# Transformer block with causal rotary attention and a gated feed-forward

A Trainium2 kernel in Tile, and a series of changes to it. Each change is traced through the code, then its result is given.

`batches` walks over batches, head groups and six steps per group. Each `one_step` emits the score, softmax and value work of attention, then a share of a cost-weighted list (`run_list`) holding the projections, output blocks and feed-forward of neighbouring batches. Matmuls and transposes run on `pe` into PSUM; `act` and `dve` evacuate it and, with `pool`, normalise, and `sp` moves data between HBM and SBUF. The wrapper `InOrder` keeps the instructions issued through it in program order on each engine, while tile dependencies and the slot count of each tag order the engines against each other. If the feed-forward weights survive a float32r copy unchanged, the exact arm splits activations into high and low float32r parts; otherwise the other arm uses fp32 matmuls for the feed-forward.

## The inputs

The reference program's inputs, by name, type and shape:

~~~text
L0_attn_hidden_states: float32 [16, 512, 512]
L0_attn_Wq: float32 [512, 512]
L0_attn_bq: float32 [512]
L0_attn_Wk: float32 [512, 512]
L0_attn_bk: float32 [512]
L0_attn_Wv: float32 [512, 512]
L0_attn_bv: float32 [512]
L0_attn_Wo: float32 [512, 512]
L0_attn_bo: float32 [512]
L0_ffn_gate_w: float32 [1408, 512]
L0_ffn_up_w: float32 [1408, 512]
L0_ffn_down_w: float32 [512, 1408]
L0_ffn_gate_s: float32 [1408]
L0_ffn_up_s: float32 [1408]
L0_ffn_down_s: float32 [512]
~~~

## The kernel

This version passes the check below.

~~~python
from collections import defaultdict
from contextlib import ExitStack
import concourse.bass as bass
import concourse.tile as tile
from concourse import mybir
from concourse.bass import ts
from concourse.masks import make_identity
from concourse._compat import with_exitstack
FP = mybir.dt.float32
FR = mybir.dt.float32r
AF = mybir.ActivationFunctionType
ALU = mybir.AluOpType
AX = mybir.AxisListType
EPS = 1e-5
BIG = 1e30
P = 128
T = 512
C = 512
DH = 16
H = C // DH
W = DH + 1
NB = T // P
NC = C // P
NG = H // 4
WIDTH = H * W + 32 - W + 1
STEPS = 6
MM = 1.0
TR = 0.15
M1 = 0.27
S_SETS = [[(3, 0, 512)], [(0, 384, 128), (2, 0, 384)], [(1, 0, 256)]]
S_DIAG = [(384, 512), (256, 512), (128, 256)]
ST_SETS = [[(0, 0, 512)], [(3, 0, 128), (1, 128, 384)], [(2, 0, 256)]]
class InOrder:
    def __init__(self, tc, engine):
        self.tc, self.engine = tc, engine
    def __getattr__(self, name):
        f = getattr(self.engine, name)
        def call(*args, **kwargs):
            return self.tc.keep_in_program_order(f(*args, **kwargs))
        return call
class Block:
    def __init__(self, tc, ctx, a):
        self.tc, self.a = tc, a
        nc = self.nc = tc.nc
        self.pe = InOrder(tc, nc.tensor)
        self.dve = InOrder(tc, nc.vector)
        self.act = InOrder(tc, nc.scalar)
        self.pool = InOrder(tc, nc.gpsimd)
        self.sp = InOrder(tc, nc.sync)
        self.B = a["x"].shape[0]
        self.F = a["wd"].shape[0]
        self.NF = self.F // P
        pool = lambda name, **k: ctx.enter_context(tc.tile_pool(name=name, **k))
        self.const = pool("const", bufs=1)
        self.work = pool("work", bufs=2)
        self.small = pool("small", bufs=5)
        self.dram = pool("dram", bufs=1, space=bass.MemoryType.DRAM)
        self.ps_s = pool("ps_s", bufs=1, space=bass.MemoryType.PSUM)
        self.ps_t = pool("ps_t", bufs=1, space=bass.MemoryType.PSUM)
        self.ps_av = pool("ps_av", bufs=1, space=bass.MemoryType.PSUM)
        self.ps_d = pool("ps_d", bufs=3, space=bass.MemoryType.PSUM)
        self.todo = defaultdict(list)
        self.step = 0
        self.exact = False
        for name in "xts xns xnts x1s x2ts ks qs mxs nms pts avs ots ocs rcs wts hts wfs yas xrs pieces".split():
            setattr(self, name, {})
        self.constants()
    def tile(self, shape, tag, bufs=None, pool=None, dtype=FP):
        kw = {} if bufs is None else {"bufs": bufs}
        return (pool or self.work).tile(shape, dtype, tag=tag, name=tag, **kw)
    def psum(self, name):
        return self.ps_d.tile([P, 512], FP, tag="d", name=name)
    def later(self, steps, f, *args):
        self.todo[self.step + steps].append((f, args))
    def constants(self):
        nc, a, con = self.nc, self.a, self.const
        for tb in range(NB):
            self.load_x(0, tb, ("x", "xr")[tb // 2], 2)
        ncol = sum(n for _, n in a["cols"][1])
        cols = con.tile([P, ncol], FP, tag="cols", name="cols")
        self.sp.dma_start(out=cols, in_=a["cols"][0])
        self.col, at = {}, 0
        for name, n in a["cols"][1]:
            self.col[name] = cols[:, at : at + n]
            at += n
        turn = con.tile([P, 2, T], FP, tag="turn", name="turn")
        self.cos, self.sin = turn[:, 0, :], turn[:, 1, :]
        nc.scalar.dma_start(out=turn, in_=a["turn"])
        for half in range(2):
            self.load_w(0, "q", half)
        for tb in range(NB):
            self.load_x(1, tb, "x1", 4)
        for half in range(2):
            self.load_w(0, "k", half)
        self.ident = con.tile([P, P], FP, tag="ident", name="ident")
        make_identity(nc, self.ident)
        self.neghalf = con.tile([P, 1], FP, tag="neghalf", name="neghalf")
        nc.gpsimd.memset(self.neghalf, -0.5)
        self.row = {}
        for name in ("bo", "dscale"):
            self.row[name] = con.tile([P, C], FP, tag=name, name=name)
            nc.scalar.dma_start(out=self.row[name], in_=a[name].partition_broadcast(P))
        self.gh = con.tile([P, self.NF], FP, tag="gh", name="gh")
        self.gu = con.tile([P, self.NF], FP, tag="gu", name="gu")
        self.mask = con.tile([P, 2 * P], FP, tag="mask", name="mask")
        nc.gpsimd.memset(self.mask, 0.0)
        for i in range(2):
            m = self.mask[:, ts(i, P)]
            nc.gpsimd.affine_select(
                out=m, in_=m, compare_op=ALU.is_ge, fill=-BIG, base=0, pattern=[[-1, P]], channel_multiplier=1
            )
        self.v17 = []
        for i in range(2):
            t = con.tile([P, NB, WIDTH], FP, tag=f"v17_{i}", name=f"v17_{i}")
            nc.gpsimd.memset(t, 0.0)
            nc.gpsimd.memset(t[:, :, DH : H * W : W], 1.0)
            self.v17.append(t)
        self.one = con.tile([P, P], FR, tag="one", name="one")
        nc.vector.memset(self.one.bitcast(FP), 1.0)
        self.qd, self.kd, self.od, self.rd = [], [], [], []
        for par in range(2):
            for c in range(NC):
                self.qd.append(self.dram.tile([P, 2, T], FP, tag=f"qd{par}{c}", name="qd"))
                self.kd.append(self.dram.tile([2, P, T], FP, tag=f"kd{par}{c}", name="kd"))
                self.od.append(self.dram.tile([8 * 32, T], FP, tag=f"od{par}{c}", name="od"))
                self.rd.append(self.dram.tile([8, T], FP, tag=f"rd{par}{c}", name="rd"))
        self.wgs = self.dram.tile([self.NF, P, 2, NC, P], FP, tag="wgs", name="wgs")
        self.wds = self.dram.tile([self.F, C], FP, tag="wds", name="wds")
        self.wd = con.tile([P, self.NF, C], FR, tag="wd", name="wd")
        self.xn1 = self.dram.tile([P, NC, T], FP, tag="xn1", name="xn1")
        self.odd = con.tile([P, 2 * self.NF], FP, tag="odd", name="odd")
        self.flag = con.tile([1, 1], mybir.dt.int32, tag="flag", name="flag")
        self.ones = con.tile([P, 1], FP, tag="ones", name="ones")
        nc.vector.memset(self.ones, 1.0)
    def load_checks(self):
        a, n = self.a, 2 * NC * P
        ht = self.tile([P, self.NF, T], "ht", bufs=1).rearrange("p f t -> p (f t)")
        xl = self.tile([P, NC, T], "xntfl", bufs=1).rearrange("p c t -> p (c t)")
        places = [ht[:, ts(i, n)] for i in range(self.NF * T // n)] + [xl[:, ts(i, n)] for i in range(NC * T // n)]
        small = [tag for tag, k in (("oc", 4), ("q2", 3), ("kh", 3), ("kl", 3)) for _ in range(k)]
        self.wgu0, self.wd0 = [], []
        def load(f):
            w = places.pop() if 3 <= f < self.NF - 1 else self.tile([P, n], "wf", bufs=3)
            self.sp.dma_start(out=w, in_=a["wgu"][f].rearrange("p w c j -> p (w c j)"))
            self.wgu0.append(w)
        for f in range(self.NF - 1):
            load(f)
        for f in range(self.NF):
            tag = small.pop()
            w = self.tile([P, C], tag, bufs=4 if tag == "oc" else 3)
            self.sp.dma_start(out=w, in_=a["wd"][ts(f, P), :])
            self.wd0.append(w)
        self.load_last = lambda: load(self.NF - 1)
    def check_weights(self):
        def check(i, w, r):
            self.act.copy(r, w)
            self.dve.scalar_tensor_tensor(w, w, 1.0, r, ALU.mult, ALU.not_equal, accum_out=self.odd[:, i : i + 1])
        def gate_up(f):
            if f == 1:
                self.load_last()
            w = self.wgu0[f]
            check(f, w, self.tile(list(w.shape), "pt", bufs=4, dtype=FR))
        def down(f):
            check(self.NF + f, self.wd0[f], self.wd[:, f, :])
        def total():
            n = self.small.tile([P, 1], FP, tag="ln_ve", name="odd_sum")
            self.dve.reduce_sum(out=n, in_=self.odd, axis=AX.X)
            p = self.psum("pm")
            self.pe.matmul(p[0:1, 0:1], n, self.ones, start=True, stop=True)
            self.dve.tensor_copy(self.flag, p[0:1, 0:1])
        return [lambda f=f, g=g: g(f) for g in (gate_up, down) for f in range(self.NF)] + [total]
    def load_x(self, b, tb, tag="x", bufs=2):
        t = self.tile([P, C], tag, bufs=bufs)
        self.sp.dma_start(out=t, in_=self.a["x"][b, ts(tb, P), :])
        self.xts[b, tb] = t
    def load_w(self, b, name, half):
        t = self.tile([P, NC, C // 2] if name in "qk" else [P, NC // 2, C], "w", bufs=4)
        self.sp.dma_start(out=t, in_=self.a["w" + name][half])
        self.wts[b, name, half] = t
    def load_xn1(self):
        t = self.xnts["a", 1] = self.tile([P, NC, T], "xnta", bufs=1)
        self.sp.dma_start(out=t, in_=self.xn1)
    def stats(self, src):
        st = self.small.tile([P, 6], FP, tag="ln_st", name="ln_st")
        mv = self.small.tile([P, 2], FP, tag="ln_mv", name="ln_mv")
        ve = self.small.tile([P, 1], FP, tag="ln_ve", name="ln_ve")
        rstd = self.small.tile([P, 1], FP, tag="ln_rstd", name="ln_rstd")
        shift = self.small.tile([P, 1], FP, tag="ln_sh", name="ln_sh")
        self.dve.bn_stats(out=st, in_=src)
        self.dve.bn_aggr(out=mv, in_=st)
        self.dve.tensor_scalar_add(ve, mv[:, 1:2], EPS)
        self.pool.tensor_tensor(rstd, ve, self.neghalf, ALU.pow)
        self.pool.tensor_scalar(shift, mv[:, 0:1], rstd, -1.0, ALU.mult, ALU.mult)
        return rstd, shift
    def scaled(self, out, src, mr):
        self.act.activation(out, src, AF.Identity, bias=mr[1], scale=mr[0])
    def turn(self, tiles, key, tb, to, big):
        st = {}
        def go(c):
            if c == 0:
                st["p"] = self.psum("px")
            self.pe.transpose(st["p"][:, ts(c, P)], tiles[key, tb][:, ts(c, P)], self.ident)
            if c == NC - 1:
                del tiles[key, tb]
                p = st["p"].rearrange("p (c t) -> p c t", c=NC)
                if big == "xntf" and self.exact:
                    if tb == 0:
                        to[key] = [self.tile([P, NC, T], big + i, bufs=1, dtype=FR) for i in ("", "l")]
                    hi, lo = (t[:, :, ts(tb, P)] for t in to[key])
                    self.act.copy(hi, p)
                    self.dve.tensor_tensor(lo, p, hi, ALU.subtract)
                    return
                if tb == 0:
                    to[key] = self.tile([P, self.NF if big == "ht" else NC, T], big, bufs=1)[:, 0:NC, :]
                self.act.copy(to[key][:, :, ts(tb, P)], p)
        return [(TR, lambda c=c: go(c)) for c in range(NC)]
    def product(self, name, n, lhs, rhs, tail, cost=MM):
        st = {}
        def go(i):
            if i == 0:
                st["p"] = self.psum(name)
            self.pe.matmul(st["p"], lhs(i), rhs(i), start=(i == 0), stop=(i == n - 1))
            if i == n - 1:
                tail(st["p"])
        return [(cost, lambda i=i: go(i)) for i in range(n)]
    def norm_1(self, b, tb):
        xt = self.xts.pop((b, tb))
        mr = self.stats(xt)
        def rest():
            xn = self.tile([P, C], "xn", bufs=2)
            self.scaled(xn, xt, mr)
            self.xns[("a", b), tb] = xn
            if tb + 2 < NB:
                self.load_x(b, tb + 2)
        return rest
    def v_block(self, b, tb):
        def tail(p):
            self.act.copy(
                self.v17[b % 2][:, tb, 0 : H * W].rearrange("p (h w) -> p h w", w=W)[:, :, 0:DH],
                p.rearrange("p (h d) -> p h d", d=DH),
            )
        return self.product("pv", NC, lambda c: self.xnts["a", b][:, c, ts(tb, P)], lambda c: self.wts[b, "v", c // 2][:, c % 2, :], tail)
    def fold_bias(self):
        bo = self.row["bo"]
        def tail(p):
            self.dve.tensor_tensor(bo, p, bo, ALU.add)
        return self.product(
            "po",
            NC,
            lambda c: self.col["bv"][:, c : c + 1].to_broadcast([P, P]),
            lambda c: self.wts[-1, "o", c // 2][:, c % 2, :],
            tail,
        )
    def qk_block(self, b, name, c):
        bias = self.col["b" + name]
        st = {}
        def tail(p):
            ya = st["a"] = self.tile([P, T], "ya", bufs=1)
            ys = st["s"] = self.tile([P, T], "ys", bufs=1)
            for h in range(2):
                i, o = slice(64 * h, 64 * h + 64), slice(64 - 64 * h, 128 - 64 * h)
                self.act.activation(ys[o, :], p[i, :], AF.Identity, bias=bias[i, c : c + 1])
            self.dve.scalar_tensor_tensor(ya, p, bias[:, c : c + 1], self.cos, ALU.add, ALU.mult)
            self.pool.tensor_tensor(ys, ys, self.sin, ALU.mult)
        def rest():
            ya, ys = st["a"], st["s"]
            self.dve.tensor_tensor(ya, ya, ys, ALU.add)
            hi, lo = st["y"] = [self.tile([P, T], n, bufs=2, dtype=FR) for n in ("yh", "yl")]
            self.act.copy(hi, ya)
            self.pool.tensor_tensor(lo, ya, hi, ALU.subtract)
        def store():
            i = (b % 2) * NC + c
            for part, y in enumerate(st["y"]):
                if name == "q":
                    d = self.qd[i][:, part, :].rearrange("(h r) t -> h r t", r=DH)
                else:
                    d = self.kd[i][part].rearrange("(h r) t -> h r t", r=DH)
                for h in range(2):
                    self.sp.dma_start(out=d[:, 8 * h : 8 * h + 8, :], in_=y[64 * h : 64 * h + 64, :].bitcast(FP))
        return self.product(
            "p" + name, NC, lambda i: self.wts[b, name, c // 2][:, i, ts(c % 2, P)], lambda i: self.xnts["a", b][:, i, :], tail
        ), rest, store
    def o_block(self, b, tb):
        st = {}
        def tail(p):
            x1 = st["x1"] = self.tile([P, C], "x1", bufs=4)
            self.dve.tensor_tensor(x1, p, self.row["bo"], ALU.add)
            st["mr"] = self.stats(x1)
        def rest_1():
            x1 = self.x1s[b, tb] = st["x1"]
            self.scaled(x1, x1, st["mr"])
            self.pool.tensor_tensor(x1, x1, self.xrs.pop((b, tb)), ALU.add)
            if tb + 2 < NB:
                self.load_xr(b, tb + 2)
        def rest_2():
            st["mr"] = self.stats(st["x1"])
        def rest_3():
            xn = self.tile([P, C], "xn", bufs=2)
            self.scaled(xn, st["x1"], st["mr"])
            self.xns[("f", b), tb] = xn
        return self.product(
            "po", NC, lambda c: self.ocs[b, c][:, ts(tb, P)], lambda c: self.wts[b, "o", c // 2][:, c % 2, :], tail
        ), rest_1, rest_2, rest_3
    def load_xr(self, b, tb):
        t = self.tile([P, C], "xr", bufs=2)
        self.sp.dma_start(out=t, in_=self.a["x"][b, ts(tb, P), :])
        self.xrs[b, tb] = t
    def load_wf(self, b, f):
        if self.exact:
            t = self.tile([P, 2, NC, P], "wf", bufs=3, dtype=FR)
            self.sp.dma_start(out=t.bitcast(FP), in_=self.wgs[f])
        else:
            t = self.tile([P, 2, NC, P], "wf", bufs=3)
            self.sp.dma_start(out=t, in_=self.a["wgu"][f])
        self.wfs[b, f] = t
    def gate_up(self, b, f):
        st = {}
        def tail_g(p):
            st["g"] = p
            sg = st["sg"] = self.tile([P, T], "sg", bufs=2)
            self.act.activation(sg, p, AF.Tanh, scale=self.gh[:, f : f + 1])
            self.dve.scalar_tensor_tensor(sg, sg, 1.0, p, ALU.add, ALU.mult)
        def tail_u(p):
            if f == 0:
                self.hts[b] = self.tile([P, self.NF, T], "ht", bufs=1)
            self.dve.scalar_tensor_tensor(self.hts[b][:, f, :], p, self.gu[:, f : f + 1], st["sg"], ALU.mult, ALU.mult)
        if self.exact:
            x = lambda i: self.xnts["f", b][i % 2][:, i // 2, :]
            w = lambda k: (lambda i: self.wfs[b, f][:, k, i // 2, :])
            g = self.product("pg", 2 * NC, w(0), x, tail_g, M1)
            return g + self.product("pu", 2 * NC, w(1), x, tail_u, M1)
        x = lambda c: self.xnts["f", b][:, c, :]
        g = self.product("pg", NC, lambda c: self.wfs[b, f][:, 0, c, :], x, tail_g)
        u = self.product("pu", NC, lambda c: self.wfs[b, f][:, 1, c, :], x, tail_u)
        return g + u
    def down(self, b, tb):
        st = {}
        def tail(p):
            y = st["y"] = self.tile([P, C], "y", bufs=2)
            self.dve.tensor_tensor(y, p, self.row["dscale"], ALU.mult)
            st["mr"] = self.stats(y)
        def rest():
            y = st["y"]
            self.scaled(y, y, st["mr"])
            self.pool.tensor_tensor(y, y, self.x1s.pop((b, tb)), ALU.add)
        def store():
            self.sp.dma_start(out=self.a["out"][b, ts(tb, P), :], in_=st["y"])
        if self.exact:
            return self.product(
                "pd",
                2 * self.NF,
                lambda i: self.pieces[b, tb, i // 8][i % 2][:, i // 2 % 4, :],
                lambda i: self.wd[:, i // 2, :],
                tail,
                M1,
            ), rest, store
        return self.product(
            "pd", self.NF, lambda f: self.hts[b][:, f, ts(tb, P)], lambda f: self.wd[:, f, :], tail
        ), rest, store
    def split(self, b, tb, k):
        n = min(4, self.NF - 4 * k)
        h = self.hts[b][:, 4 * k : 4 * k + n, ts(tb, P)]
        hi, lo = (self.tile([P, 4, P], i, bufs=2, dtype=FR) for i in ("hh", "hl"))
        self.act.copy(hi[:, 0:n, :], h)
        self.pool.tensor_tensor(lo[:, 0:n, :], h, hi[:, 0:n, :], ALU.subtract)
        self.pieces[b, tb, k] = hi, lo
    @staticmethod
    def merge(items, f, after, key=None):
        items.append(("after", after, f, key))
    @staticmethod
    def laid(items):
        out, waiting = [], []
        for item in items:
            if item[0] == "after":
                waiting.append([*item[1:]])
                continue
            if item[0] == "need":
                for w in [w for w in waiting if w[2] == item[1]]:
                    out.append((0, w[1]))
                    waiting.remove(w)
                continue
            out.append(item)
            for w in waiting:
                w[0] -= item[0]
            for w in [w for w in waiting if w[0] <= 0]:
                out.append((0, w[1]))
                waiting.remove(w)
        return out + [(0, w[1]) for w in waiting]
    def dense(self, b):
        L = []
        nxt, old = b + 1 < self.B, b >= 1
        o, bn = b - 1, b + 1
        do = lambda f, *args: L.append((0, lambda: f(*args)))
        def qk(name, c):
            items, rest, store = self.qk_block(bn, name, c)
            L.extend(items)
            self.merge(L, rest, 3)
            self.merge(L, store, 5.5)
        if nxt:
            for tb in range(NB):
                L += self.v_block(bn, tb)
            for c in range(NC):
                if c < 2:
                    do(self.load_w, o, "o", c)
                qk("q", c)
                if c % 2:
                    do(self.load_w, bn, "k", c // 2)
        elif b < self.B:
            L.append((28 * MM, lambda: None))
        if not nxt:
            for half in range(2):
                do(self.load_w, o, "o", half)
        later = []
        if old:
            do(self.load_xr, o, 0)
            do(self.load_xr, o, 1)
            for tb in range(NB):
                items, *rests = self.o_block(o, tb)
                L += items
                for r, k in zip(rests, (3.5, 6.5, 9.5)):
                    if r is rests[2] and tb >= 2:
                        later.append(r)
                    else:
                        self.merge(L, r, k, ("f", tb))
        for c in range(NC):
            if old:
                if c < 2:
                    do(self.load_wf, o, c)
                L.append(("need", ("f", c)))
                L += self.turn(self.xns, ("f", o), c, self.xnts, "xntf")
                if c < 2:
                    self.merge(L, later[c], 5, ("f", c + 2))
            if nxt:
                qk("k", c)
        return L
    def load_group(self, n):
        b, g = divmod(n, NG)
        i, rows = (b % 2) * NC + g // 2, slice(64 * (g % 2), 64 * (g % 2) + 64)
        q = self.tile([P, T], "q2", bufs=3, dtype=FR)
        self.sp.dma_start(out=q.bitcast(FP), in_=self.qd[i][rows, :, :].rearrange("r i t -> (r i) t"))
        ks = []
        for part, tag in enumerate(("kh", "kl")):
            t = self.tile([P, T], tag, bufs=3, dtype=FR)
            k = self.kd[i][part, rows, :].unsqueeze(1).to_broadcast([64, 2, T])
            self.sp.dma_start(out=t.bitcast(FP), in_=k)
            ks.append(t)
        self.qs[n], self.ks[n] = q, ks
    def scores(self, n, m, i):
        third, pair = divmod(i, 2)
        ps = pm = None
        todo = []
        if 0 <= n < self.B * NG:
            ps = self.ps_t.tile([P, 2, T], FP, tag="st", name="st")
            q, ks, mx = self.qs[n], self.ks[n], self.mxs[n]
            for jj in range(2):
                j = 32 * (2 * pair + jj)
                r, r2 = slice(j, j + 32), slice(j, j + 2)
                todo.append([])
                for kb, at, w in ST_SETS[third]:
                    out, x = ps[:, jj, at : at + w], q[r, T - w : T]
                    todo[-1] += [
                        (out, ks[0][r, ts(kb, P)], x, True, False),
                        (out, ks[1][r, ts(kb, P)], x, False, False),
                        (out, self.one[r2, :], mx[r2, T - w : T], False, True),
                    ]
        if 0 <= m < self.B * NG:
            if n < 0 and i % 2:
                pm = self.ps_t.tile([P, 2, T], FP, tag="st", name="st")
            else:
                pm = self.ps_s.tile([P, 2, T], FP, tag="s", name="s")
            q, ks = self.qs[m], self.ks[m]
            for jj in range(2):
                j = 32 * (2 * (1 - pair) + jj)
                r = slice(j, j + 32)
                todo.append([])
                for qb, at, w in S_SETS[third]:
                    out, x = pm[:, jj, at : at + w], q[r, ts(qb, P)]
                    todo[-1] += [(out, x, ks[0][r, 0:w], True, False), (out, x, ks[1][r, 0:w], False, True)]
        for i in range(max((len(t) for t in todo), default=0)):
            for t in todo:
                if i < len(t):
                    out, l, r, first, last = t[i]
                    self.pe.matmul(out, l, r, start=first, stop=last)
        if ps is not None:
            self.weights(n, third, pair, ps)
        if pm is not None:
            self.maxima(m, third, 1 - pair, pm)
    def maxima(self, m, third, pair, s):
        if m not in self.nms:
            self.nms[m] = self.tile([P, 4, NB], "nm", bufs=2)
        nm = self.nms[m]
        blocks = S_SETS[third]
        first, last = S_DIAG[third]
        diag = s[:, :, first:last]
        mask = self.mask[:, 0 : last - first].unsqueeze(1).to_broadcast([P, 2, last - first])
        self.dve.tensor_tensor(diag, diag, mask, ALU.add)
        for qb, at, w in blocks:
            self.dve.tensor_reduce(
                out=nm[:, 2 * pair : 2 * pair + 2, qb], in_=s[:, :, at : at + w], axis=AX.X, op=ALU.max, negate=True
            )
    def turn_maxima(self, m):
        p = self.psum("pm")
        self.pe.transpose(p[0:16, 0:P], self.nms.pop(m).rearrange("p j b -> p (j b)"), self.ident)
        hi, lo = [self.tile([16, P], i, bufs=1, dtype=FR) for i in ("nmh", "nml")]
        self.act.copy(hi, p[0:16, 0:P])
        self.dve.tensor_tensor(lo, p[0:16, 0:P], hi, ALU.subtract)
        mx = self.mxs[m] = self.tile([P, T], "mx", bufs=2, dtype=FR)
        def put():
            for i, t in enumerate((hi, lo)):
                self.sp.dma_start(out=mx[i:P:32, :].bitcast(FP), in_=t.bitcast(FP))
        self.later(1, put)
    def weights(self, n, third, pair, ps):
        pt = self.tile([P, 2, T], "pt", bufs=4)
        w = sum(w for _, _, w in ST_SETS[third])
        self.act.activation(pt[:, :, :w], ps[:, :, :w], AF.Exp, scale=0.25)
        if len(ST_SETS[third]) == 2:
            d = pt[:, :, 0 : 2 * P]
            pat = [[0, 2], [0, 2], [1, P]]
        else:
            d = pt[:, :, 0:P]
            pat = [[0, 2], [1, P]]
        self.pool.affine_select(out=d, in_=d, compare_op=ALU.is_ge, fill=0.0, base=0, pattern=pat, channel_multiplier=-1)
        self.pts[n, third, pair] = pt
    def values(self, n, third):
        b, g = divmod(n, NG)
        if third == 0:
            self.avs[n] = self.ps_av.tile([P, T], FP, tag="av", name="av")
        av = self.avs[n]
        for kb, at, w in ST_SETS[third]:
            for j in range(4):
                h = 4 * g + j
                self.pe.matmul(
                    av[32 * j : 32 * j + 32, T - w : T],
                    self.v17[b % 2][:, kb, h * W : h * W + 32],
                    self.pts[n, third, j // 2][:, j % 2, at : at + w],
                    start=(kb == 0),
                    stop=(third == 2),
                )
        for pair in range(2):
            del self.pts[n, third, pair]
        if third == 2:
            del self.ks[n], self.qs[n], self.mxs[n]
            ot = self.tile([P, T], "ot", bufs=1)
            self.act.copy(ot, self.avs.pop(n))
            i = (b % 2) * NC + g // 2
            self.later(1, lambda: self.sp.dma_start(out=self.od[i][P * (g % 2) : P * (g % 2) + P, :], in_=ot))
            if g % 2:
                self.later(2, self.sums, b, g // 2)
    def sums(self, b, c):
        i = (b % 2) * NC + c
        od = self.od[i].rearrange("(h w) t -> h w t", w=32)
        s = self.tile([P, 32], "sum", bufs=2)
        self.sp.dma_start(out=s, in_=od[:, DH, :].rearrange("h (u t) -> h u t", t=32))
        oc = self.ocs[b, c] = self.tile([P, T], "oc", bufs=4)
        self.sp.dma_start(out=oc, in_=od[:, 0:DH, :])
        self.later(1, self.sums_2, b, c, s)
    def sums_2(self, b, c, s):
        i = (b % 2) * NC + c
        self.dve.reciprocal(s, s)
        self.sp.dma_start(out=self.rd[i].rearrange("h (u t) -> h u t", t=32), in_=s)
        rc = self.tile([P, T], "xr", bufs=2)
        self.sp.dma_start(out=rc, in_=self.rd[i].unsqueeze(1).to_broadcast([8, DH, T]))
        self.later(2, lambda: self.pool.tensor_tensor(self.ocs[b, c], self.ocs[b, c], rc, ALU.mult))
    def run_list(self, L, steps):
        L = self.laid(L)
        total = sum(c for c, _ in L)
        done, i = 0.0, 0
        for s in range(steps):
            goal = total * (s + 1) / steps
            while i < len(L) and (done + L[i][0] / 2 < goal or s == steps - 1):
                L[i][1]()
                done += L[i][0]
                i += 1
            yield
    def ffn_list(self, o, nxt2):
        L = []
        do = lambda f, *args: L.append((0, lambda: f(*args)))
        NK = (self.NF + 3) // 4
        for f in range(self.NF if o is not None else 0):
            if f + 2 < self.NF:
                do(self.load_wf, o, f + 2)
            L += self.gate_up(o, f)
            if self.exact and (f % 4 == 3 or f == self.NF - 1):
                do(self.split, o, 0, f // 4)
            if nxt2 is not None:
                if 3 <= f < 7:
                    do(self.load_w, nxt2, "vq"[(f - 3) // 2], (f - 3) % 2)
                elif 7 <= f < 9:
                    do(self.load_x, nxt2, f - 7)
        if o is None:
            for tb in range(2):
                do(self.load_x, nxt2, tb)
            for k in range(4):
                do(self.load_w, nxt2, "vq"[k // 2], k % 2)
        for tb in range(NB):
            if nxt2 is not None:
                st = {}
                def first(tb=tb, st=st):
                    st["rest"] = self.norm_1(nxt2, tb)
                do(first)
                self.merge(L, lambda st=st: st["rest"](), 4, ("a", tb))
            if o is not None:
                items, rest, store = self.down(o, tb)
                if self.exact and tb + 1 < NB:
                    for k in range(NK):
                        L += items[8 * k : 8 * k + 8]
                        do(self.split, o, tb + 1, k)
                else:
                    L += items
                self.merge(L, rest, 4)
                self.merge(L, store, 8)
            if nxt2 is not None:
                L.append(("need", ("a", tb)))
                L += self.turn(self.xns, ("a", nxt2), tb, self.xnts, "xnta")
        return L
    def one_step(self, work, n, i):
        for f, args in self.todo.pop(self.step, []):
            f(*args)
        third, pair = divmod(i, 2)
        if i == 0 and n + 2 < self.B * NG:
            self.load_group(n + 2)
        self.scores(n, n + 2 if third >= 1 else n + 1, i)
        if i == 2 and 0 <= n + 1 < self.B * NG:
            self.turn_maxima(n + 1)
        for t, at in ((0, 3), (1, 5), (2, 7)):
            k, j = divmod(at, STEPS)
            if j == i and 0 <= n - k < self.B * NG:
                self.values(n - k, t)
        next(work, None)
        self.step += 1
    def front(self):
        nc = self.nc
        self.load_checks()
        checks = self.check_weights()
        def check(n):
            for _ in range(min(n, len(checks) - 1)):
                checks.pop(0)()
        def norm(b, tb):
            xt = self.xts.pop((b, tb))
            mr = self.stats(xt)
            def rest():
                xn = self.xns[("a", b), tb] = self.tile([P, C], "xn", bufs=2)
                if b == 0:
                    self.dve.tensor_scalar(xn, xt, mr[0], mr[1], ALU.mult, ALU.add)
                else:
                    self.scaled(xn, xt, mr)
            return rest
        def turn(b, tb):
            for _, f in self.turn(self.xns, ("a", b), tb, self.xnts, ("xnta", "xntf")[b]):
                f()
        rest = None
        for tb in range(NB):
            now = norm(0, tb)
            if tb:
                rest()
                turn(0, tb - 1)
            rest = now
        rest()
        turn(0, NB - 1)
        r = [norm(1, 0), norm(1, 1)]
        check(1)
        for f in r:
            f()
        rests = []
        for name in "qk":
            for c in range(NC):
                items, rest, store = self.qk_block(0, name, c)
                for _, f in items[:2]:
                    f()
                for f in rests:
                    f()
                for _, f in items[2:]:
                    f()
                rests = [rest, store]
                if name == "q":
                    if c < 2:
                        turn(1, c)
                        r = norm(1, c + 2)
                        check(1)
                        r()
                    else:
                        turn(1, c)
                check(2)
            if name == "q":
                for half in range(2):
                    self.load_w(0, "v", half)
            else:
                self.sp.dma_start(out=self.xn1, in_=self.xnts["a", 1])
        for f in rests:
            f()
        check(len(checks))
        nc.vector.tensor_scalar_mul(self.gh, self.col["gs"], 0.5)
        nc.vector.tensor_tensor(self.gu, self.gh, self.col["us"], ALU.mult)
        for tb in range(NB):
            for _, f in self.v_block(0, tb):
                f()
            if tb == 2:
                checks.pop(0)()
        self.wts[1, "v", 0], self.wts[1, "v", 1] = self.wts[0, "v", 0], self.wts[0, "v", 1]
        for tb in range(2):
            for _, f in self.v_block(1, tb):
                f()
    def first_list(self):
        L = []
        do = lambda f, *args: L.append((0, lambda: f(*args)))
        do(self.load_xn1)
        for half in range(2):
            do(self.load_w, 1, "v", half)
        for tb in range(2, NB):
            L += self.v_block(1, tb)
        for half in range(2):
            do(self.load_w, 1, "q", half)
        for tb in range(2):
            do(self.load_x, 2, tb)
        def qk(name, c):
            items, rest, store = self.qk_block(1, name, c)
            L.extend(items)
            self.merge(L, rest, 3)
            self.merge(L, store, 5.5)
        for c in range(NC):
            if c < 2:
                do(self.load_w, -1, "o", c)
            qk("q", c)
            if c % 2:
                do(self.load_w, 1, "k", c // 2)
        for c in range(NC):
            st = {}
            def first(c=c, st=st):
                st["rest"] = self.norm_1(2, c)
            do(first)
            self.merge(L, lambda st=st: st["rest"](), 2, ("a", c))
            qk("k", c)
            L.append(("need", ("a", c)))
            L += self.turn(self.xns, ("a", 2), c, self.xnts, "ht")
        L += self.fold_bias()
        for k in range(4):
            do(self.load_w, 2, "vq"[k // 2], k % 2)
        if self.exact:
            for f in range(self.NF):
                L.insert(16 + 6 * f, (0, lambda f=f: self.sp.dma_start(out=self.wgs[f], in_=self.a["wgu"][f])))
        return L
    def run(self):
        self.front()
        odd = self.nc.values_load(self.flag, min_val=0, max_val=1 << 22)
        kept = {k: v.copy() for k, v in vars(self).items() if isinstance(v, dict)}
        with self.tc.If(odd == 0) as arm:
            self.exact = True
            self.batches()
            self.flush()
        vars(self).update(kept)
        with arm.Else():
            self.exact = False
            self.step = 0
            self.sp.dma_start(out=self.wds, in_=self.a["wd"])
            self.wd = self.wd.bitcast(FP)
            self.sp.dma_start(out=self.wd, in_=self.wds.rearrange("(f p) c -> p f c", p=P))
            self.batches()
    def flush(self):
        for k in sorted(self.todo):
            for f, args in self.todo.pop(k):
                f(*args)
    def batches(self):
        B = self.B
        work = self.run_list(self.first_list(), 56)
        self.load_group(0)
        for n, i0 in ((-2, 2), (-1, 0)):
            for i in range(i0, STEPS):
                self.one_step(work, n, i)
        for b in range(B):
            if b:
                L = self.dense(b) + self.ffn_list(b - 1, b + 2 if b + 2 < B else None)
                work = self.run_list(L, NG * STEPS)
            for g in range(NG):
                for i in range(STEPS):
                    self.one_step(work, b * NG + g, i)
        for i in range(STEPS + 2):
            self.one_step(iter(()), B * NG + i // STEPS, i % STEPS)
        for _, f in self.laid(self.dense(B) + self.ffn_list(B - 1, None)):
            f()
@with_exitstack
def kernel_body(ctx, tc, **a):
    Block(tc, ctx, a).run()
def rope_table(np):
    frame, gamma = 144, 0.5
    theta = np.float32(10000.0) ** (-np.arange(0, DH, 2, dtype=np.float32) / np.float32(DH))
    place = np.arange(T)
    temporal = np.floor((place // frame) * gamma)
    angle = sum((p.astype(np.float32)[:, None] * theta).astype(np.float64) for p in (place, temporal))
    cos = np.tile(np.cos(angle).T, (16, 1))
    sin = np.tile(np.sin(angle).T, (8, 1))
    return cos.astype(np.float32), np.concatenate([-sin, sin]).astype(np.float32)
def kernel(**inputs):
    import numpy as np
    import concourse.bacc as bacc
    from concourse.bass_utils import run_bass_kernel_spmd
    a = {k: np.asarray(v) for k, v in inputs.items()}
    x = a["L0_attn_hidden_states"]
    ins, cols = {"x": x}, {}
    order = np.arange(C).reshape(NC, 8, 2, DH // 2).transpose(0, 2, 1, 3).reshape(-1)
    for w in "qkvo":
        m, v = a[f"L0_attn_W{w}"].T, a[f"L0_attn_b{w}"]
        if w in "qk":
            ins[f"w{w}"] = m[:, order].reshape(NC, P, 2, C // 2).transpose(2, 1, 0, 3)
        else:
            ins[f"w{w}"] = m.reshape(2, NC // 2, P, C).transpose(0, 2, 1, 3)
        if w == "o":
            ins["bo"] = v
        else:
            cols[f"b{w}"] = (v[order] if w in "qk" else v).reshape(NC, P).T
    g, u = (a[f"L0_ffn_{n}_w"].reshape(-1, P, NC, P).transpose(0, 3, 2, 1) for n in ("gate", "up"))
    ins["wgu"] = np.stack([g, u], 2)
    ins["wd"] = a["L0_ffn_down_w"].T
    cols["gs"] = a["L0_ffn_gate_s"].reshape(-1, P).T
    cols["us"] = a["L0_ffn_up_s"].reshape(-1, P).T
    ins["cols"] = np.concatenate(list(cols.values()), 1)
    ins["dscale"] = a["L0_ffn_down_s"]
    ins["turn"] = np.stack(rope_table(np), 1)
    nc = bacc.Bacc("TRN2", target_bir_lowering=False, num_devices=1, dynamic_dma_scratch_size=1024)
    arrays, args = {}, {}
    for name, v in ins.items():
        v = np.ascontiguousarray(v)
        arrays[f"in_{name}"] = v
        args[name] = nc.dram_tensor(f"in_{name}", v.shape, mybir.dt.from_np(v.dtype), kind="ExternalInput").ap()
    args["cols"] = args["cols"], [(name, v.shape[1]) for name, v in cols.items()]
    out = nc.dram_tensor("out_0", x.shape, FP, kind="ExternalOutput").ap()
    with tile.TileContext(nc) as tc:
        kernel_body(tc, **args, out=out)
    r = run_bass_kernel_spmd(nc, [arrays], core_ids=[0])
    return r.results[0]["out_0"]
~~~

## The check

Each version is built for the chip and then run in the instruction-level simulator with its race detector on. The run must end, and the outputs must be finite and agree with the reference within bounds. A version can fail by a data race (a PSUM bank conflict among them), a semaphore race, a deadlock, NaN or inf, wrong values, a read of memory that it has not written, or a refusal by the build. The simulator fills memory that was never written with NaN and refuses most reads of bytes that still belong to an earlier tile. Tile gives a tile its slot at its first write; tiles of one tag take their slots in the order in which the code first writes them, while other ready work may be reordered; a deadlock over slots is found when the kernel is built.

## Change 1, to the kernel above

This one passes the check and is taken as given; some later changes start from it.

~~~diff
--- before.py
+++ after.py
@@ -613,6 +613,30 @@
                 L.append(("need", ("a", tb)))
                 L += self.turn(self.xns, ("a", nxt2), tb, self.xnts, "xnta")
         return L
+    def last_list(self):
+        L = []
+        do = lambda f, *args: L.append((0, lambda: f(*args)))
+        o = self.B - 1
+        for tb in range(2):
+            do(self.load_xr, o, tb)
+        blocks = [self.o_block(o, tb) for tb in range(NB)]
+        n = NC - 1
+        def rests(tb):
+            for r, k in zip(blocks[tb][1:], (2.5, 5, 7.5)):
+                self.merge(L, r, k, ("f", tb))
+        for tb in range(2):
+            L += blocks[tb][0][:n]
+        L += self.downs(o - 1, None, (2,))
+        for tb in range(NB):
+            L += blocks[tb][0][n if tb < 2 else 0 :]
+            rests(tb)
+        for f in range(2):
+            do(self.load_wf, o, f)
+        L += self.downs(o - 1, None, (3,))
+        for tb in range(NB):
+            L.append(("need", ("f", tb)))
+            L += self.turn(self.xns, ("f", o), tb, self.xnts, "xntf")
+        return L + self.gate_ups(o, None) + self.downs(o, None)
     def one_step(self, work, n, i):
         for f, args in self.todo.pop(self.step, []):
             f(*args)
~~~

## Change 2, to the kernel above

~~~diff
--- before.py
+++ after.py
@@ -283,7 +283,8 @@
     def o_block(self, b, tb):
         st = {}
         def tail(p):
-            x1 = st["x1"] = self.tile([P, C], "x1", bufs=4)
+            tag, bufs = ("x", 2) if (b, tb) == (self.B - 1, NB - 1) else ("x1", 4)
+            x1 = st["x1"] = self.tile([P, C], tag, bufs=bufs)
             self.dve.tensor_tensor(x1, p, self.row["bo"], ALU.add)
             st["mr"] = self.stats(x1)
         def rest_1():
~~~

In `o_block`, the `x1` tile of the last batch's last row block takes tag `x` with two buffers instead of tag `x1` with four. Two things are to be checked: whether a slot of tag `x` is free when that tile is first written, and whether the tile keeps its contents until `rest` of `down` adds it to `y`.

Tag `x` has two slots and is otherwise written by `load_x`, first in `constants` and then batch by batch. The last loads are those of batch `B - 1`. They are emitted in `first_list` when `B` is 3 and in the list of batch `B - 3` otherwise, and the same list runs `norm_1` on all four blocks. Their readers, `bn_stats` on `dve` and `scaled` on `act`, are thus emitted before batch `B - 2` begins. `o_block(B - 1, 3)` runs in `dense(B)`, after the last step, so both slots are free and the `dve` write in `tail` waits for no later instruction.

The tile is [P, C] in `FP`, like every other `x` tile. `rest_1` scales it on `act`, adds `xr` on `pool` and stores the tile in `x1s[b, tb]`; `rest` of `down` takes it by that key, not by its tag. The slot is held until this last reader. No `load_x` follows in the arm, and the first one of the `Else` arm comes after the whole first arm, so nothing overwrites the contents.

Verdict: it passes the check.

Result: the version passed the check.

## Change 3, on top of change 1

~~~diff
--- before.py
+++ after.py
@@ -283,7 +283,8 @@
     def o_block(self, b, tb):
         st = {}
         def tail(p):
-            x1 = st["x1"] = self.tile([P, C], "x1", bufs=4)
+            tag, bufs = ("x", 2) if (b, tb) == (self.B - 1, NB - 1) else ("x1", 4)
+            x1 = st["x1"] = self.tile([P, C], tag, bufs=bufs)
             self.dve.tensor_tensor(x1, p, self.row["bo"], ALU.add)
             st["mr"] = self.stats(x1)
         def rest_1():
@@ -405,9 +406,7 @@
                 qk("q", c)
                 if c % 2:
                     do(self.load_w, bn, "k", c // 2)
-        elif b < self.B:
-            L.append((28 * MM, lambda: None))
-        if not nxt:
+        else:
             for half in range(2):
                 do(self.load_w, o, "o", half)
         later = []
@@ -572,11 +571,10 @@
                 done += L[i][0]
                 i += 1
             yield
-    def ffn_list(self, o, nxt2):
+    def gate_ups(self, o, nxt2):
         L = []
         do = lambda f, *args: L.append((0, lambda: f(*args)))
-        NK = (self.NF + 3) // 4
-        for f in range(self.NF if o is not None else 0):
+        for f in range(self.NF):
             if f + 2 < self.NF:
                 do(self.load_wf, o, f + 2)
             L += self.gate_up(o, f)
@@ -587,28 +585,27 @@
                     do(self.load_w, nxt2, "vq"[(f - 3) // 2], (f - 3) % 2)
                 elif 7 <= f < 9:
                     do(self.load_x, nxt2, f - 7)
-        if o is None:
-            for tb in range(2):
-                do(self.load_x, nxt2, tb)
-            for k in range(4):
-                do(self.load_w, nxt2, "vq"[k // 2], k % 2)
-        for tb in range(NB):
+        return L
+    def downs(self, o, nxt2, tbs=range(NB)):
+        L = []
+        do = lambda f, *args: L.append((0, lambda: f(*args)))
+        NK = (self.NF + 3) // 4
+        for tb in tbs:
             if nxt2 is not None:
                 st = {}
                 def first(tb=tb, st=st):
                     st["rest"] = self.norm_1(nxt2, tb)
                 do(first)
                 self.merge(L, lambda st=st: st["rest"](), 4, ("a", tb))
-            if o is not None:
-                items, rest, store = self.down(o, tb)
-                if self.exact and tb + 1 < NB:
-                    for k in range(NK):
-                        L += items[8 * k : 8 * k + 8]
-                        do(self.split, o, tb + 1, k)
-                else:
-                    L += items
-                self.merge(L, rest, 4)
-                self.merge(L, store, 8)
+            items, rest, store = self.down(o, tb)
+            if self.exact and tb + 1 < NB:
+                for k in range(NK):
+                    L += items[8 * k : 8 * k + 8]
+                    do(self.split, o, tb + 1, k)
+            else:
+                L += items
+            self.merge(L, rest, 4)
+            self.merge(L, store, 8)
             if nxt2 is not None:
                 L.append(("need", ("a", tb)))
                 L += self.turn(self.xns, ("a", nxt2), tb, self.xnts, "xnta")
@@ -792,14 +789,22 @@
                 self.one_step(work, n, i)
         for b in range(B):
             if b:
-                L = self.dense(b) + self.ffn_list(b - 1, b + 2 if b + 2 < B else None)
+                L = self.dense(b)
+                if b < B - 1:
+                    L += self.gate_ups(b - 1, b + 2 if b + 2 < B else None)
+                    if b < B - 2:
+                        L += self.downs(b - 1, b + 2)
+                else:
+                    L = self.downs(b - 2, None) + L + self.gate_ups(b - 1, None)
                 work = self.run_list(L, NG * STEPS)
             for g in range(NG):
                 for i in range(STEPS):
                     self.one_step(work, b * NG + g, i)
+        L = [(0, lambda half=half: self.load_w(B - 1, "o", half)) for half in range(2)]
+        work = self.run_list(L + self.downs(B - 2, None, (0, 1)), STEPS + 2)
         for i in range(STEPS + 2):
-            self.one_step(iter(()), B * NG + i // STEPS, i % STEPS)
-        for _, f in self.laid(self.dense(B) + self.ffn_list(B - 1, None)):
+            self.one_step(work, B * NG + i // STEPS, i % STEPS)
+        for _, f in self.laid(self.last_list()):
             f()
 @with_exitstack
 def kernel_body(ctx, tc, **a):
~~~

The feed-forward list is split into `gate_ups` and `downs`, late `downs` move into following batches' lists, and `last_list` closes the run. Two things are to be checked: whether `sums` can get an `oc` slot without holding up `sp` transfers that the PE needs before the releasing `o_block` matmuls, and whether the third `hh`/`hl` pieces get slots across the `gate_ups`–`downs` boundary.

`values` finishes group 1 of batch `B - 2` at step 13, so `sums(B - 2, 0)` runs at step 15. All four `oc` slots hold `ocs[B - 3, 0..3]`; the first goes free with the first matmul of `o_block(B - 3, 3)`. The list of this batch no longer holds `downs`: in the exact arm it totals 66.4 + 4.32·`NF` units. `places` allows `NF` up to 12, so at most 118.24. That matmul lies at 44.5, and the goal of step 17 is at most 118.24 · 18 / 48 = 44.34. It is emitted in step 18 or later, after that step's `scores`.

`put` for group 3, queued at step 14, follows `sums` in the `todo` of step 15. On `sp` it stands behind the `oc` load, and `scores` of group 3 at step 18 reads the `mx` it fills. The `oc` load waits for the `o_block` matmul, which waits on `pe` behind `scores`, which waits for `put`, which waits on `sp` behind the `oc` load.

The third `hh`/`hl` piece of batch `B - 3` closes this same list at step 47, beyond the circle.

Verdict: it deadlocks.

Result: the version deadlocked.

~~~text
DeadlockException: Deadlock detected!
Tile oc_31802 (needed by I-31803, InstDMACopy from kernel.py::39) is waiting for a slot of tag 'oc' (without tag= or offset=, a tile's tag is its name) of pool 'work' (bufs=4); all of that tag's slots are held by oc_29630, oc_30206, oc_30746, oc_31354.
If the tiles on a line above must be live at the same time, raise bufs= for their tag or give some of them another tag.
  line 855, in kernel: with tile.TileContext(nc) as tc:
~~~

## Change 4, to the kernel above

This one passes the check and is taken as given; a later change starts from it.

~~~diff
--- before.py
+++ after.py
@@ -428,7 +428,7 @@
                     do(self.load_wf, o, c)
                 L.append(("need", ("f", c)))
                 L += self.turn(self.xns, ("f", o), c, self.xnts, "xntf")
-                if c < 2:
+                if c < len(later):
                     self.merge(L, later[c], 5, ("f", c + 2))
             if nxt:
                 qk("k", c)
~~~

## Change 5, on top of change 4

~~~diff
--- before.py
+++ after.py
@@ -545,7 +545,7 @@
             i = (b % 2) * NC + g // 2
             self.later(1, lambda: self.sp.dma_start(out=self.od[i][P * (g % 2) : P * (g % 2) + P, :], in_=ot))
             if g % 2:
-                self.later(2, self.sums, b, g // 2)
+                self.later(8 if b == self.B - 2 and g < NG - 1 else 2, self.sums, b, g // 2)
     def sums(self, b, c):
         i = (b % 2) * NC + c
         od = self.od[i].rearrange("(h w) t -> h w t", w=32)
~~~

For batch `B - 2`, `values` schedules `sums` eight steps ahead instead of two for all but the last head pair of groups. Two things are to be checked: whether all four `ocs` tiles of that batch are loaded and scaled before `o_block` reads them, and whether the later first writes of the `oc` and `xr` tiles still find slots without blocking `sp`.

Counted from the start of batch `B - 2`, `values` finishes groups 1, 3, 5 and 7 at steps 13, 25, 37 and 49. With the new delays `sums` runs at 21, 33, 45 and 51, `sums_2` one step later, and the `pool` multiply at 24, 36, 48 and 54. `o_block(B - 2, 0)` stands in the next batch's list behind a 28-unit entry. That list is at most 46.4 + 12·12 = 190.4 units over 48 steps, in the inexact arm with `NF` at its limit of 12. Its first matmul, at 28.5, comes at step 48 + 7 or later, so all four tiles are scaled before it.

The `oc` load of step 21 needs a slot of batch `B - 3`. The first matmul of `o_block(B - 3, 3)` lies at 44.5 of at least 124.7 units when `NF` is 9 or more, and is emitted by step 17; `sp` does not wait on later `pe` work.

The last `load_xr` tile of that batch is read at 51.6 units, by step 19. The `rc` tiles of 22, 34, 46 and 52 are each read two steps later, so `xr` slots are free too.

Verdict: it passes the check.

Result: the version passed the check.

## Change 6, on top of change 1

~~~diff
--- before.py
+++ after.py
@@ -62,6 +62,7 @@
         self.todo = defaultdict(list)
         self.step = 0
         self.exact = False
+        self.spare = [(self.B - 2, 2), (self.B - 2, 3), (self.B - 1, 3)]
         for name in "xts xns xnts x1s x2ts ks qs mxs nms pts avs ots ocs rcs wts hts wfs yas xrs pieces".split():
             setattr(self, name, {})
         self.constants()
@@ -283,7 +284,8 @@
     def o_block(self, b, tb):
         st = {}
         def tail(p):
-            x1 = st["x1"] = self.tile([P, C], "x1", bufs=4)
+            tag, bufs = ("x", 2) if (b, tb) in self.spare else ("x1", 4)
+            x1 = st["x1"] = self.tile([P, C], tag, bufs=bufs)
             self.dve.tensor_tensor(x1, p, self.row["bo"], ALU.add)
             st["mr"] = self.stats(x1)
         def rest_1():
@@ -386,7 +388,7 @@
                 out.append((0, w[1]))
                 waiting.remove(w)
         return out + [(0, w[1]) for w in waiting]
-    def dense(self, b):
+    def dense(self, b, between=()):
         L = []
         nxt, old = b + 1 < self.B, b >= 1
         o, bn = b - 1, b + 1
@@ -405,9 +407,7 @@
                 qk("q", c)
                 if c % 2:
                     do(self.load_w, bn, "k", c // 2)
-        elif b < self.B:
-            L.append((28 * MM, lambda: None))
-        if not nxt:
+        else:
             for half in range(2):
                 do(self.load_w, o, "o", half)
         later = []
@@ -418,17 +418,18 @@
                 items, *rests = self.o_block(o, tb)
                 L += items
                 for r, k in zip(rests, (3.5, 6.5, 9.5)):
-                    if r is rests[2] and tb >= 2:
+                    if r is rests[2] and tb >= 2 and nxt:
                         later.append(r)
                     else:
                         self.merge(L, r, k, ("f", tb))
+        L += between
         for c in range(NC):
             if old:
                 if c < 2:
                     do(self.load_wf, o, c)
                 L.append(("need", ("f", c)))
                 L += self.turn(self.xns, ("f", o), c, self.xnts, "xntf")
-                if c < 2:
+                if c < len(later):
                     self.merge(L, later[c], 5, ("f", c + 2))
             if nxt:
                 qk("k", c)
@@ -545,7 +546,7 @@
             i = (b % 2) * NC + g // 2
             self.later(1, lambda: self.sp.dma_start(out=self.od[i][P * (g % 2) : P * (g % 2) + P, :], in_=ot))
             if g % 2:
-                self.later(2, self.sums, b, g // 2)
+                self.later(8 if b == self.B - 2 and g < NG - 1 else 2, self.sums, b, g // 2)
     def sums(self, b, c):
         i = (b % 2) * NC + c
         od = self.od[i].rearrange("(h w) t -> h w t", w=32)
@@ -572,11 +573,10 @@
                 done += L[i][0]
                 i += 1
             yield
-    def ffn_list(self, o, nxt2):
+    def gate_ups(self, o, nxt2):
         L = []
         do = lambda f, *args: L.append((0, lambda: f(*args)))
-        NK = (self.NF + 3) // 4
-        for f in range(self.NF if o is not None else 0):
+        for f in range(self.NF):
             if f + 2 < self.NF:
                 do(self.load_wf, o, f + 2)
             L += self.gate_up(o, f)
@@ -587,28 +587,27 @@
                     do(self.load_w, nxt2, "vq"[(f - 3) // 2], (f - 3) % 2)
                 elif 7 <= f < 9:
                     do(self.load_x, nxt2, f - 7)
-        if o is None:
-            for tb in range(2):
-                do(self.load_x, nxt2, tb)
-            for k in range(4):
-                do(self.load_w, nxt2, "vq"[k // 2], k % 2)
-        for tb in range(NB):
+        return L
+    def downs(self, o, nxt2, tbs=range(NB)):
+        L = []
+        do = lambda f, *args: L.append((0, lambda: f(*args)))
+        NK = (self.NF + 3) // 4
+        for tb in tbs:
             if nxt2 is not None:
                 st = {}
                 def first(tb=tb, st=st):
                     st["rest"] = self.norm_1(nxt2, tb)
                 do(first)
                 self.merge(L, lambda st=st: st["rest"](), 4, ("a", tb))
-            if o is not None:
-                items, rest, store = self.down(o, tb)
-                if self.exact and tb + 1 < NB:
-                    for k in range(NK):
-                        L += items[8 * k : 8 * k + 8]
-                        do(self.split, o, tb + 1, k)
-                else:
-                    L += items
-                self.merge(L, rest, 4)
-                self.merge(L, store, 8)
+            items, rest, store = self.down(o, tb)
+            if self.exact and tb + 1 < NB:
+                for k in range(NK):
+                    L += items[8 * k : 8 * k + 8]
+                    do(self.split, o, tb + 1, k)
+            else:
+                L += items
+            self.merge(L, rest, 4)
+            self.merge(L, store, 8)
             if nxt2 is not None:
                 L.append(("need", ("a", tb)))
                 L += self.turn(self.xns, ("a", nxt2), tb, self.xnts, "xnta")
@@ -792,14 +791,23 @@
                 self.one_step(work, n, i)
         for b in range(B):
             if b:
-                L = self.dense(b) + self.ffn_list(b - 1, b + 2 if b + 2 < B else None)
+                if b < B - 1:
+                    L = self.dense(b)
+                    L += self.gate_ups(b - 1, b + 2 if b + 2 < B else None)
+                    if b < B - 2:
+                        L += self.downs(b - 1, b + 2)
+                else:
+                    L = self.downs(b - 2, None, (0, 1)) + self.dense(b, self.downs(b - 2, None, (2, 3)))
+                    L += self.gate_ups(b - 1, None)
                 work = self.run_list(L, NG * STEPS)
             for g in range(NG):
                 for i in range(STEPS):
                     self.one_step(work, b * NG + g, i)
+        L = [(0, lambda half=half: self.load_w(B - 1, "o", half)) for half in range(2)]
+        work = self.run_list(L + self.downs(B - 2, None, (0, 1)), STEPS + 2)
         for i in range(STEPS + 2):
-            self.one_step(iter(()), B * NG + i // STEPS, i % STEPS)
-        for _, f in self.laid(self.dense(B) + self.ffn_list(B - 1, None)):
+            self.one_step(work, B * NG + i // STEPS, i % STEPS)
+        for _, f in self.laid(self.last_list()):
             f()
 @with_exitstack
 def kernel_body(ctx, tc, **a):
~~~

The last batches' `downs` are redistributed around `dense`, some `x1` tiles move to tag `x`, and `sums` is delayed for batch `B - 2`. Two things are to be checked: whether the third `xn` tile in `dense(B - 1)` can get a slot without `act` blocking work that precedes the releasing turn, and whether the third `hh`/`hl` pieces get slots across the `gate_ups`–`downs` boundary.

In `dense(B - 1)` `nxt` is false, so `later` stays empty and `rest_3` of block 2 is merged 9.5 units after its product, inside `between`. Both `xn` slots are held until turns that follow `between`, and `act` would stand at `scaled` with `Exp` work behind it. That is a fault, but `act` meets another one earlier. At the `gate_ups`–`downs` boundary, the readers that the third piece of block 0 waits for head the next list.

`downs(b - 2, None, (0, 1))` also splits block 2, because `tb + 1 < NB` at `tb` = 1. `split(B - 3, 2, 2)` finds both `hh` slots held by pieces 0 and 1 of block 2. Their reader `down(B - 3, 2)` lies in `between`, behind 16 units of `o_block`, at most 2.01 units a step.

Let the split fall in step s. Step s + 1 still gets the one `st` slot, but its `Exp` queues on `act` behind the `hh` copy. The `scores` of step s + 2 need that slot and stop `pe` before `down(B - 3, 2)`. The copy waits for `down`, `down` for `scores`, `scores` for `Exp`, and `Exp` for the copy.

Verdict: it deadlocks.

Result: the version deadlocked.

~~~text
DeadlockException: Deadlock detected!
Tile hh_33490 (needed by I-33492, InstTensorCopy from kernel.py::39) is waiting for a slot of tag 'hh' (without tag= or offset=, a tile's tag is its name) of pool 'work' (bufs=2); all of that tag's slots are held by hh_33405, hh_33444.
Tile st_33531 (needed by I-33533, InstMatmult from kernel.py::39) is waiting for a slot of tag 'st' (without tag= or offset=, a tile's tag is its name) of pool 'ps_t' (bufs=1); all of that tag's slots are held by st_33504.
If the tiles on a line above must be live at the same time, raise bufs= for their tag or give some of them another tag.
  line 858, in kernel: with tile.TileContext(nc) as tc:
~~~
